# A change to a kernel

A Trainium2 kernel in raw Bass. Each change is traced through the code before it is run; then its result is given, and at the end why.

## The inputs

From the reference program:

~~~python
kernel_name = 'mk_xattn_ffn_d1_seqx_r4_fd9c96'
~~~

The reference program's inputs, by name, type and shape:

~~~text
x: float32 [4, 512, 512]
ctx_2048: float32 [4, 512, 512]
mask_BxSx4224_bf0: bool [4, 512, 1056]
L0_xattn_wq: float32 [512, 512]
L0_xattn_wk: float32 [512, 512]
L0_xattn_wv: float32 [512, 512]
L0_xattn_wo: float32 [512, 512]
L0_ffn_gate_w: float32 [64, 512]
L0_ffn_gate_up_proj: float32 [64, 512, 384]
L0_ffn_down_proj: float32 [64, 192, 512]
L0_ffn_shared_gate_w: float32 [384, 512]
L0_ffn_shared_up_w: float32 [384, 512]
L0_ffn_shared_down_w: float32 [512, 384]
~~~

## The kernel

This version passes the check below. Parts that the changes do not touch are left out, as marked.

~~~python
from contextlib import ExitStack
import numpy as np
import concourse.bass as bass
from concourse import mybir
F32 = mybir.dt.float32
F32R = mybir.dt.float32r
BF16 = mybir.dt.bfloat16
I32 = mybir.dt.int32
U32 = mybir.dt.uint32
ALU = mybir.AluOpType
ACT = mybir.ActivationFunctionType
AX = mybir.AxisListType
P = 128
B, S, D = 4, 512, 512
T = B * S
C = D // P
NT = S // P
KV = 2 * S
E, K, CAP = 64, 6, 128
I = 192
SI = 2 * I
EPS = 1e-5
SCALE = float(D) ** -0.5
ROWS = T + CAP
OVER = float(1 << 20)
BANKS = 4
FIRST = [("xnT", i) for i in range(NT)] + [("q", m) for m in range(C)] + [("k", m) for m in range(C)] + [("v", 0)]
def groups_of(more):
    nxt = more * 1
    return (
        [("pT", n) for n in range(6)] + [("v", 1), ("pT", 6), ("pT", 7), ("v", 2), ("v", 3)]
        + [("av", 0), ("av", 1)] + [("xnT", 0), ("xnT", 1)] * nxt + [("av", 2), ("av", 3)]
        + [("xnT", 2), ("xnT", 3)] * nxt + [("wo", i) for i in range(NT)]
        + [("q", 0), ("q", 1)] * nxt + [("x2T", i) for i in range(NT)] + [("q", 2), ("q", 3)] * nxt
        + ([("logitsT", 0), ("k", 0), ("logits", 0), ("k", 1), ("k", 2), ("k", 3), ("v", 0), ("pos", 0), ("pos", 1)]
           if more else [("logits", 0), ("logits", 1), ("pos", 0), ("tab", 0), ("tabw", 0)])
    )
GROUPS = {"first": FIRST, True: groups_of(True), False: groups_of(False)}
PER = len(GROUPS[True])
assert PER % BANKS == 0
AT = {key: {name: n for n, name in enumerate(groups)} for key, groups in GROUPS.items()}
SPLIT = {key: [g for g in groups if g[0] in ("xnT", "q", "k", "v", "pT", "av", "x2T")]
         for key, groups in GROUPS.items()}
SPLIT_AT = {key: {name: n for n, name in enumerate(groups)} for key, groups in SPLIT.items()}
FIRST_ITEMS = ["gate", "wq'", "wk'", "ctxT'", "wv'"]
ITEMS = ["ctx", "wo", "ctxT'", "wq'", "wk'", "wv'"]
LAST_ITEMS = ["ctx", "wo", "sg", "su", "sd"]
WSLOT = {"wq'": 0, "wk'": 1, "wv'": 0, "wo": 1}
def place(b, key, group):
    return AT[key][group] if key == "first" else len(FIRST) + b * PER + AT[key][group]
def split_place(b, key, group):
    if key == "first":
        return SPLIT_AT[key][group]
    return len(SPLIT["first"]) + b * len(SPLIT[True]) + SPLIT_AT[key][group]
def item_index(key, name):
    if key == "first":
        return FIRST_ITEMS.index(name)
    return len(FIRST_ITEMS) + (ITEMS if key else LAST_ITEMS).index(name)
def item_place(b, key, name):
    return item_index(key, name) + (0 if key == "first" else b * len(ITEMS))
def wait_alone(eng, sem, value, passed):
    eng.wait_ge(sem, value)
    eng.sem_inc(passed, 1)
def attention_and_router(nc, ctx, sem, t, table, x2_rows, second_sum, x2T_kept, kept):
    def sb(name, shape, dt=F32):
        return ctx.enter_context(nc.sbuf_tensor(name, shape, dt))
    def pair(name, shape):
        return sb(name + "_hi", shape, F32R), sb(name + "_lo", shape, F32R)
    ident, slot, rows, own = kept.ident, kept.slot, kept.rows, kept.own
    stage = sb("stage", [P, 2, C * D])
    w = pair("w", [P, 2, C * D])
    gate = sb("gate", [P, C, 2, E], F32R)
# ... lines 73 to 91 left out
    before = sb("before", [P, P], BF16)
    ones = sb("ones", [P, P], BF16)
    iota_e = sb("iota_e", [P, E])
    half = sb("half", [P, NT])
# ... lines 96 to 116 left out
    earlier = sb("earlier", [P, NT + 1, E], BF16)
# ... lines 118 to 121 left out
    def plain(h):
        return h.bitcast(F32)
    def three(operand):
        return tuple(h[:, 0:3, :] for h in operand)
    kept.sg, kept.su = [tuple(h[:, 0:3, :].rearrange("p c n -> p (c n)") for h in k) for k in (kT, ctxT)]
    kept.sd = three(xnT)
    kept.shidT = tuple(h[:, C:C + 3, :] for h in pT)
    kept.x2T = {0: v, 1: v, 2: x2T, 3: x2T}
# ... lines 130 to 134 left out
    bank = ctx.enter_context(nc.psum_tensor("bank", [P, BANKS, 512], F32))
    scores = ctx.enter_context(nc.psum_tensor("scores", [P, 2, KV], F32))
# ... lines 137 to 174 left out
    kept.idx_ready = sem("idx_ready")
    kept.routed = sem("routed")
    kept.x2T_loaded = [sem("x2T_loaded0"), sem("x2T_loaded1")]
    kept.x2_stored, kept.base_stored, kept.pads_stored = x2_stored, base_stored, pads_stored
    kept.item_low, kept.shared_split = item_low, item_place(B - 1, False, "sd") + 1 + 2
    kept.attended = place(B - 1, False, ("av", C - 1)) + 1
    kept.rows_ready, kept.slots_free = rows_ready, slots_free
    kept.sum_cleared = sem("sum_cleared")
    kept.group_full, kept.projected = group_full, place(B - 1, False, ("wo", NT - 1)) + 1
# ... lines 184 to 189 left out
    def flat(operand):
        return tuple(h[:, :, :].rearrange("p c n -> p (c n)") for h in operand)
    def weight(name):
        return tuple(h[:, WSLOT[name], :].rearrange("p (c n) -> p c n", n=D) for h in w)
    def item_dest(name):
        if name in WSLOT:
            return tuple(h[:, WSLOT[name], :] for h in w)
        if name == "gate":
            return gate[:, :, 0, :], gate[:, :, 1, :]
        if name in ("sg", "su"):
            return kept.sg if name == "sg" else kept.su
        if name == "sd":
            return tuple(h.rearrange("p c n -> p (c n)") for h in kept.sd)
        return flat({"ctxT'": ctxT, "ctx": cx}[name])
    def item_stage(key, name):
        to = stage[:, item_index(key, name) % 2, :]
        if name == "gate":
            return to[:, 0:C * E].rearrange("p (c e) -> p c e", e=E)
        return to[:, 0:3 * D] if name in ("sg", "su", "sd") else to
    def split_dest(group):
        kind, n = group
        if kind in ("xnT", "x2T"):
            return tuple(h[:, :, n * P:(n + 1) * P] for h in (xnT if kind == "xnT" else x2T))
        if kind == "pT":
            i, c = n // 2, (n % 2) * 4
            return tuple(h[:, c:c + 4, i * P:(i + 1) * P] for h in pT)
        to = {"q": qT, "k": kT, "v": v, "av": qT}[kind]
        return tuple(h[:, n:n + 1, :] for h in to)
    def bank_of(key, group):
        return bank[:, (AT[key][group] + (0 if key == "first" else len(FIRST))) % BANKS, :]
    def split_source(key, group):
        inner = P if group[0] in ("xnT", "x2T", "pT") else 512
        return bank_of(key, group).rearrange("p (c n) -> p c n", n=inner)
# ... lines 223 to 283 left out
    def gpsimd(pool):
        steps = [0]
        def link(ins):
            steps[0] += 1
            ins.then_inc(pool_step, 1)
            pool.wait_ge(pool_step, steps[0])
# ... lines 290 to 313 left out
        def first_norm(n):
            pool.wait_ge(var_ready, n + 1)
            pool.tensor_tensor(rstd[:, :], veps[:, :], half[:, :], ALU.pow).then_inc(rstd_ready, 1)
        def body(b, more):
            for i in range(NT):
# ... lines 319 to 345 left out
    def scalar(act, two):
        def high_item(b, key, name):
            n = item_index(key, name)
            loads = n // 2 + 1 if key == "first" else b * (len(ITEMS) // 2) + n // 2 + 1
            act.wait_ge(stage_loaded[n % 2], loads * 16)
            act.activation(item_dest(name)[0], item_stage(key, name), ACT.Copy).then_inc(item_high, 1)
        def after(b, key, group):
            act.wait_ge(group_full, place(b, key, group) + 1)
        def high(b, key, group):
            after(b, key, group)
            act.activation(split_dest(group)[0], split_source(key, group), ACT.Copy).then_inc(high_done, 1)
        def exp(b, i):
            act.wait_ge(negmax_ready, b * NT + i + 1)
            act.activation(pbuf[:, i % 2, :], scores[:, i % 2, :], ACT.Exp,
                           bias=negmax[:, i:i + 1], scale=SCALE,
                           accum_out=rowsum[:, i:i + 1]).then_inc(exp_done, 1)
        def body(b, more):
            def h(*groups):
                for group in groups:
                    high(b, more, group)
# ... lines 366 to 385 left out
            else:
                high_item(b, more, "sd")
                act.wait_ge(group_full, kept.projected)
                two.act_weights(act, 0, 2)
                two.act_silu(act, 0)
            if more:
                h(("q", 0), ("q", 1))
            h(*[("x2T", i) for i in range(NT)])
            if not more:
                two.act_high(act, 0)
                two.act_silu(act, 1)
            if more:
                high_item(b, more, "wk'")
                h(("q", 2), ("q", 3))
                high_item(b, more, "wv'")
                h(("k", 0))
            act.wait_ge(negtop_ready, b + 1)
# ... lines 403 to 410 left out
                    h(("k", 1))
            if not more:
                act.wait_ge(hot_ready, 1)
                for i in range(NT):
                    act.activation(hot_tok[:, i * K:(i + 1) * K, :], hot[:, i * K:(i + 1) * K, :], ACT.Copy,
                                   scale=value[:, i:i + 1]).then_inc(hot_tok_ready, 1)
                two.act_silu(act, 2)
                two.act_high(act, 1)
                two.act_high(act, 2)
                act.wait_ge(hot_w_made, 1)
                for n in range(2):
                    act.activation(hot_w[n][:, :, 0, :], hot[:, n * 2 * K:(n + 1) * 2 * K, :],
                                   ACT.Copy).then_inc(hot_w_high, 1)
            if more:
                h(("k", 2), ("k", 3))
            if more:
                h(("v", 0))
                act.wait_ge(x2_stored, (b + 1) * 16 * NT)
                exp(b + 1, 0)
                exp(b + 1, 1)
        for name in ("gate", "wq'"):
            high_item(0, "first", name)
        for i in range(NT):
# ... lines 434 to 448 left out
    def vector(dve, two):
        LINKS = 38
# ... lines 451 to 453 left out
        def link(ins, alone=False):
            step[0] += 1
            ins.then_inc(vec_step, 1)
            if batch[0] is None:
                first[0] = step[0]
                dve.wait_ge(vec_step, step[0])
            elif alone:
                wait_alone(dve, vec_step, batch[0] * LINKS + first[0] + step[0], passed)
            else:
                dve.wait_ge(vec_step, batch[0] * LINKS + first[0] + step[0])
        def low_item(b, key, name):
            dve.wait_ge(item_high, item_place(b, key, name) + 1)
            hi, lo = item_dest(name)
            dve.tensor_tensor(lo, item_stage(key, name), hi.bitcast(F32),
                              ALU.subtract).then_inc(item_low, 1)
        def low(b, key, group):
            dve.wait_ge(high_done, split_place(b, key, group) + 1)
            hi, lo = split_dest(group)
            dve.tensor_tensor(lo, split_source(key, group), hi.bitcast(F32),
                              ALU.subtract).then_inc(group_taken, 1)
        def layernorm_stats(by_tile=False):
            for i in range(NT):
                if by_tile:
                    dve.wait_ge(x_tile_loaded[i], 16)
                last = dve.bn_stats(stats[:, i, :], xn[:, i, :])
            link(last, alone=True)
            for i in range(NT):
                last = dve.bn_aggr(mv[:, i, :], stats[:, i, :])
            link(last)
            dve.tensor_scalar(veps[:, :], mv[:, :, 1], EPS, None, ALU.add).then_inc(var_ready, 1)
        def layernorm_apply():
            for i in range(NT):
                dve.tensor_scalar(xn[:, i, :], xn[:, i, :], mv[:, i, 0:1], rstd[:, i:i + 1],
                                  ALU.subtract, ALU.mult).then_inc(xn_ready, 1)
        def maximum(b, i):
            dve.wait_ge(scores_full, b * NT + i + 1)
            link(dve.reduce_max(mx[:, i:i + 1], scores[:, i % 2, :], AX.X))
            dve.tensor_scalar(negmax[:, i:i + 1], mx[:, i:i + 1], -SCALE, None,
                              ALU.mult).then_inc(negmax_ready, 1)
        def last_routes(b, after):
            products = kept.products
            tmp = products[0][:, 0:3 * E].rearrange("p (a e) -> p a e", e=E)
            two.dve_hid(dve, 0)
            two.dve_weights(dve, 0, 1)
            two.dve_low(dve, 0)
            two.dve_weights(dve, 1, 2)
            low_logits = products[3][:, 0:2 * E].rearrange("p (i e) -> p i e", e=E)
            for n in range(2):
                tiles = (2 * n, 2 * n + 1)
                after(("logits", n))
                sides = bank_of(False, ("logits", n))[:, 0:4 * E].rearrange("p (i h e) -> p i h e", h=2, e=E)
                link(dve.tensor_copy(low_logits, sides[:, :, 1, :]))
# ... lines 506 to 509 left out
            link(last)
            dve.tensor_scalar(negtop[:, :], top8[:, :, 0], -1.0, None, ALU.mult).then_inc(negtop_ready, 1)
            for i in range(NT):
                last = dve.max_index(arg8[:, i, :], top8[:, i, :], logits[:, i, :])
# ... lines 514 to 521 left out
            third = [products[k][:, 0:NT * E].rearrange("p (i e) -> p i e", e=E) for k in range(3)]
            for k in range(3):
                last = dve.tensor_tensor(third[k], hot_of[:, :, 2 * k, :], hot_of[:, :, 2 * k + 1, :], ALU.add)
            link(last)
            link(dve.tensor_tensor(chosen[:, :, :], third[0], third[1], ALU.add))
            dve.tensor_tensor(chosen_b[:, :, :], chosen[:, :, :], third[2], ALU.add).then_inc(chosen_ready, 1)
            two.dve_hid(dve, 1)
            after(("pos", 0))
            pos = bank_of(False, ("pos", 0))[:, 0:NT * E].rearrange("p (i e) -> p i e", e=E)
            for i in range(NT):
                last = dve.tensor_tensor(products[i][:, 0:K * E].rearrange("p (k e) -> p k e", e=E), hot_of[:, i, :, :],
                                         pos[:, i, :].unsqueeze(1).to_broadcast([P, K, E]), ALU.mult)
            link(last)
            dve.nop().then_inc(group_taken, 1)
# ... lines 536 to 538 left out
            link(last)
            for i in range(NT):
                dve.tensor_tensor(at_slot[i // 2][:, (i % 2) * K:(i % 2 + 1) * K, :],
                                  iota_s.unsqueeze(1).to_broadcast([P, K, CAP]),
                                  posk[:, i, :].unsqueeze(2).to_broadcast([P, K, CAP]),
                                  ALU.is_equal).then_inc(slots_hot, 1)
            two.dve_low(dve, 1)
            dve.wait_ge(kept.tab_loaded, 16)
            after(("tab", 0))
            added = bank_of(False, ("tab", 0))[:, 0:E]
            dve.scalar_tensor_tensor(out=tmp[:, 0, :], in0=added, scalar=0.0,
                                     in1=own[:, 0:1].to_broadcast([P, E]), op0=ALU.not_equal, op1=ALU.mult)
            link(dve.tensor_tensor(tmp[:, 1, :], added, kept.tab[:, :, 0], ALU.add))
            link(dve.tensor_tensor(kept.idx_all[:, 0:E], tmp[:, 1, :], tmp[:, 0, :], ALU.subtract))
            dve.nop().then_inc(group_taken, 1)
            dve.nop().then_inc(kept.idx_ready, 1)
            two.dve_hid(dve, 2)
            two.dve_low(dve, 2)
            dve.wait_ge(router_exp, (b + 1) * 2 * NT)
            link(dve.reciprocal(einv[:, :], esum[:, :]))
            link(dve.tensor_tensor(weight_k[:, :, :], e8[:, :, 0:K], einv[:, :].unsqueeze(2).to_broadcast([P, NT, K]),
                                   ALU.mult))
            dve.wait_ge(hot_tok_ready, NT)
            link(dve.tensor_tensor(hot, hot, weight_k[:, :, :].rearrange("p i k -> p (i k)").unsqueeze(2)
                                   .to_broadcast([P, NT * K, E]), ALU.mult))
            dve.nop().then_inc(hot_w_made, 1)
            for n in range(2):
# ... lines 566 to 575 left out
        def body(b, more):
            step[0] = 0
            batch[0] = b
            def after(group):
                dve.wait_ge(group_full, place(b, more, group) + 1)
            def l(*groups):
                for group in groups:
                    low(b, more, group)
            def second_norm(i):
                dve.wait_ge(rstd_ready, b * (NT + 1) + 1 + (1 if more else 0) + i + 1)
                dve.tensor_scalar(x2[:, i, :], res[:, i, :], mv2[:, i, 0:1], rstd2[:, i:i + 1],
                                  ALU.subtract, ALU.mult).then_inc(x2_ready, 1)
            maximum(b, 2)
            l(*[("pT", n) for n in range(4)])
# ... lines 590 to 656 left out
            link(last)
            dve.tensor_scalar(negtop[:, :], top8[:, :, 0], -1.0, None, ALU.mult).then_inc(negtop_ready, 1)
            for i in range(NT):
                last = dve.max_index(arg8[:, i, :], top8[:, i, :], logits[:, i, :])
# ... lines 661 to 732 left out
    def tensor(pe, two):
        def cols(n, width=P):
            return slice(n * width, (n + 1) * width)
        ALL = slice(None)
        def project(b, key, *groups):
            for group in groups:
                kind, m = group
                wt = weight("w" + kind + "'")
                claim(b, key, group)
                if kind == "v":
                    terms = [(at(xnT, ALL, c, cols(m)), at(wt, ALL, c, ALL)) for c in range(C)]
                else:
                    terms = [(at(wt, ALL, c, cols(m)), at(xnT, ALL, c, ALL)) for c in range(C)]
                chain(key, group, terms)
        def at(operand, *index):
            return tuple(h[index] for h in operand)
        def claim(b, key, group):
            pe.wait_ge(group_taken, place(b, key, group) + 1)
        def taken(b, key, group):
            pe.wait_ge(group_taken, place(b, key, group) + 1 + BANKS)
        def item(b, key, name):
            pe.wait_ge(item_low, item_place(b, key, name) + 1 + 2)
        def chain(key, group, terms):
            for n, (still, moving) in enumerate(terms):
                last = product(pe, bank_of(key, group), still, moving, n == 0, n == len(terms) - 1)
            last.then_inc(group_full, 1)
        def transposes(b, key, group, source):
            claim(b, key, group)
            for j in range(4):
                last = pe.transpose(bank_of(key, group)[:, cols(j)], source[:, cols(j)], ident[:, :])
            last.then_inc(group_full, 1)
        def scores_of(b, i):
            if i >= 2:
                pe.wait_ge(exp_done, b * NT + i - 1)
            for half_, keys in ((0, ctxT), (1, kT)):
                for c in range(C):
                    last = product(pe, scores[:, i % 2, cols(half_, S)], at(qT, ALL, c, cols(i)),
                                   at(keys, ALL, c, ALL), c == 0, c == C - 1)
            last.then_inc(scores_full, 1)
        def last_routes(b):
            two.pe_gate(pe, 1)
            for n in range(2):
                claim(b, False, ("logits", n))
                for i in (2 * n, 2 * n + 1):
                    taken(b, False, ("x2T", i))
                    for c in range(C):
                        sides = gate[:, c, :, :].rearrange("p h e -> p (h e)")
                        out = bank_of(False, ("logits", n))[:, cols(i % 2, 2 * E)]
                        pe.matmul(out, x2T[0][:, c, cols(i)], sides, start=c == 0, stop=False)
                        last = pe.matmul(out, x2T[1][:, c, cols(i)], sides, start=False, stop=c == C - 1)
                last.then_inc(group_full, 1)
            two.pe_up(pe, 1)
            pe.wait_ge(chosen_ready, b + 1)
            claim(b, False, ("pos", 0))
            for i in range(NT):
                pos = bank_of(False, ("pos", 0))[:, cols(i, E)]
                pe.matmul(pos, ones[:, :], earlier[:, 0, :], start=True, stop=False)
                for o in range(i):
                    pe.matmul(pos, ones[:, :], chosen_b[:, o, :], start=False, stop=False)
                last = pe.matmul(pos, before[:, :], chosen_b[:, i, :], start=False, stop=True)
            last.then_inc(group_full, 1)
            two.pe_gate(pe, 2)
            two.pe_up(pe, 2)
            claim(b, False, ("tab", 0))
            pe.wait_ge(hot_tok_ready, NT)
            for i in range(NT):
                pe.wait_ge(slots_hot, i + 1)
                for k in range(K):
                    a = i * K + k
                    last = pe.matmul(bank_of(False, ("tab", 0))[:, 0:E], at_slot[i // 2][:, a % (2 * K), :],
                                     hot_tok[:, a, :], start=a == 0, stop=a == NT * K - 1)
            last.then_inc(group_full, 1)
            two.pe_gate(pe, 3)
            two.pe_up(pe, 3)
            two.pe_prologue(pe)
            claim(b, False, ("tabw", 0))
            for a in range(NT * K):
                n = a // (2 * K)
                if a % (2 * K) == 0:
                    pe.wait_ge(hot_w_ready, n + 1)
                last = pe.matmul(bank_of(False, ("tabw", 0))[:, 0:2 * E], at_slot[n][:, a % (2 * K), :],
                                 hot_w[n][:, a % (2 * K), :, :].rearrange("p h e -> p (h e)"),
                                 start=a == 0, stop=a == NT * K - 1)
            last.then_inc(group_full, 1)
        def body(b, more):
            def pT_of(i):
                pe.wait_ge(exp_done, b * NT + i + 1)
                for n in (2 * i, 2 * i + 1):
                    transposes(b, more, ("pT", n), pbuf[:, i % 2, cols(n % 2, 512)])
            def next_xnT(*tiles):
                for i in tiles:
                    pe.wait_ge(xn_ready, (b + 1) * NT + i + 1)
                    transposes(b, more, ("xnT", i), xn[:, i, :])
# ... lines 826 to 858 left out
                taken(b, more, ("xnT", NT - 1))
                item(b, more, "wq'")
                project(b, more, ("q", 0), ("q", 1))
            if not more:
                item(b, more, "sd")
                two.pe_gate(pe, 0)
                two.pe_up(pe, 0)
            for i in range(NT):
                pe.wait_ge(x2_ready, b * NT + i + 1)
                transposes(b, more, ("x2T", i), x2[:, i, :])
            if not more:
                last_routes(b)
                return
# ... lines 872 to 918 left out
    return Programs(sync, gpsimd, scalar, vector, tensor)
def product(pe, out, still, moving, first, last):
    pe.matmul(out, still[0], moving[0], start=first, stop=False)
    pe.matmul(out, still[0], moving[1], start=False, stop=False)
    return pe.matmul(out, still[1], moving[0], start=False, stop=last)
GU = C * 2 * I
HP = 2 * P
RING = 3
EO = 4
PAIRS = [(b, m) for b in (0, B - 1, *range(1, B - 1)) for m in range(3)]
LEAD_PAIRS = 4
LEAD_TILES = 2
TILES_OF = {b: [(b, i) for i in range(NT)] for b in range(B)}
def shared_events():
    events = []
    for b in (0, B - 1, *range(1, B - 1)):
        for n, pair in enumerate(PAIRS):
            if pair[0] == b and n >= LEAD_PAIRS:
                events += [("gate", n), ("up", n)]
        events += [("down", tile) for tile in TILES_OF[b]]
    return [e for e in events if e[0] != "down" or e[1] not in TILES_OF[0][:LEAD_TILES]]
EVENT_AT, BEGUN_AT = {}, {}
# ... lines 941 to 945 left out
EVENT_STEP = {event: step for step, event in EVENT_AT.items()}
SETS = [("shared", tile) for tile in TILES_OF[0][:LEAD_TILES]]
# ... lines 948 to 951 left out
SET_NO = {what: r for r, what in enumerate(SETS)}
assert len(SETS) == E + T // P and len(SETS) % 2 == 0
PIECES = [("gu", 0, 0), ("gu", 0, 1), ("gu", 1, 0), ("gu", 1, 1), ("dn", 0, 0), ("gu", 2, 0), ("gu", 2, 1),
          ("dn", 1, 0), ("gu", 3, 0), ("gu", 3, 1), ("dn", 2, 0)]
LEAD = len(PIECES)
# ... lines 957 to 959 left out
PIECE_NO = {piece: n for n, piece in enumerate(PIECES)}
def experts(nc, ctx, sem, t, table, x2_rows, second_sum, x2T_kept, kept):
    def sb(name, shape, dt=F32):
        return ctx.enter_context(nc.sbuf_tensor(name, shape, dt))
    KB = 256
    gu_raw = sb("gu_raw", [P, RING, GU])
    dn_raw = [sb(f"dn_raw{n}", [P, 2 * D]) for n in range(2)]
    gu = [(sb(f"gu_hi{n}", [P, GU], F32R), sb(f"gu_lo{n}", [P, GU], F32R)) for n in range(2)]
# ... lines 968 to 976 left out
    silu = sb("silu", [P, 2, KB])
# ... lines 978 to 980 left out
    kept.products = products
    xg = sb("xg", [P, 3, D])
    hid = sb("hid", [P, 2, HP])
# ... lines 984 to 986 left out
    xgT = sb("xgT_hi", [P, 2, D], F32R), sb("xgT_lo", [P, 2, D], F32R)
    dn_raw.append(sb("dn_raw2", [P, 2 * D]))
    ident, tab, idx_all = kept.ident, kept.tab, kept.idx_all
    ps_hidT = ctx.enter_context(nc.psum_tensor("ps_hidT", [P, 512], F32))
    ps_xgT = ctx.enter_context(nc.psum_tensor("ps_xgT", [P, 512], F32))
    ps_dn = ctx.enter_context(nc.psum_tensor("ps_dn", [P, 2, 512], F32))
    ps_gu = ctx.enter_context(nc.psum_tensor("ps_gu", [P, 2, 512], F32))
    ps_sh = ctx.enter_context(nc.psum_tensor("ps_sh", [P, 2, 512], F32))
    gu_loaded = [[sem(f"gu_loaded{n}_{part}") for part in range(2)] for n in range(RING)]
    dn_loaded = [sem(f"dn_loaded{n}") for n in range(RING)]
    gathered = [sem(f"gathered{n}") for n in range(3)]
    weights_high = sem("weights_high")
    weights_split = sem("weights_split")
    xgT_full = sem("xgT_full")
    xgT_high = sem("xgT_high")
    xgT_low = sem("xgT_low")
    gu_full = sem("gu_full")
    silu_ready = sem("silu_ready")
    hid_made = sem("hid_made")
# ... lines 1006 to 1008 left out
    sgate_full = sem("sgate_full")
    sup_full = sem("sup_full")
    ssilu_ready = sem("ssilu_ready")
    shid_made = sem("shid_made")
# ... lines 1013 to 1017 left out
    summed = sem("summed")
    def half(part):
        return slice(part * GU // 2, (part + 1) * GU // 2)
    def cols(n, width=P):
        return slice(n * width, (n + 1) * width)
    def pair_banks(n):
        return ps_gu if n in (0, 2) else ps_sh
    def banks_before(n):
        return max(0, n - 2) if n < LEAD_PAIRS else n - 1
    def load_gu(sp, n):
        for part in range(2):
            if n >= RING:
                sp.wait_ge(weights_split, PIECE_NO["gu", n - RING, part] + 1)
            sp.dma_start(gu_raw[:, n % RING, half(part)], t["gate_up"][n][:, half(part)]
                         ).then_inc(gu_loaded[n % RING][part], 16)
    def load_dn(sp, n):
        to = dn_raw[n % RING]
        if n >= RING:
            sp.wait_ge(weights_split, PIECE_NO["dn", n - RING, 0] + 1)
        sp.dma_start(to[:, 0:D], t["down"][n][0:P, :]).then_inc(dn_loaded[n % RING], 16)
        sp.dma_start(to[0:I - P, D:2 * D], t["down"][n][P:I, :]).then_inc(dn_loaded[n % RING], 16)
    def load_x2T(sp, b):
        for h in range(2):
            to = kept.x2T[b][h].rearrange("p c n -> p (c n)") if b >= 2 else \
                kept.x2T[b][h][:, :, :].rearrange("p c n -> p (c n)")
            sp.dma_start(to.bitcast(F32), x2T_kept[b, h]).then_inc(kept.x2T_loaded[b // 2], 16)
    def before_last_rows(sp):
        sp.wait_ge(kept.slots_free, B)
        sp.dma_start(tab[:, :, :].rearrange("p e b -> p (e b)"),
                     table.rearrange("(s e) b -> s (e b)", s=CAP)).then_inc(kept.tab_loaded, 16)
        sp.wait_ge(kept.group_full, kept.attended)
        load_x2T(sp, 0)
        sp.wait_ge(kept.item_low, kept.shared_split)
        load_gu(sp, 0)
        load_dn(sp, 0)
        load_gu(sp, 1)
        load_gu(sp, 2)
# ... lines 1055 to 1076 left out
    def gpsimd(pool):
        def index(what):
            kind, n = what
            n = n if kind == "expert" else E + n[0] * NT + n[1]
            return bass.IndirectOffsetOnAxis(ap=idx_all[:, n:n + 1], axis=0)
        def gather(e):
            if e >= E:
                return
            if e >= 3:
                pool.wait_ge(xgT_full, e - 2)
            pool.indirect_dma_start(out=xg[:, e % 3, :], out_offset=None, in_=x2_rows,
                                    in_offset=index(("expert", e))).then_inc(gathered[e % 3], 16)
        def add_rows(what):
            r = SET_NO[what]
            if r >= 2:
                pool.wait_ge(added[r % 2], r // 2 * 16)
            pool.wait_ge(eo_ready, r + 1)
            pool.indirect_dma_start(out=(t["out"], second_sum)[r % 2], out_offset=index(what),
                                    in_=eo[r % EO], in_offset=None,
                                    compute_op=ALU.add).then_inc(added[r % 2], 16)
        pool.wait_ge(kept.x2_stored, 16 * NT * B)
        pool.wait_ge(kept.base_stored, 16 * NT * (B + 1))
        pool.wait_ge(kept.idx_ready, 1)
        for e in range(3):
            gather(e)
# ... lines 1102 to 1115 left out
        pool.dma_start(t["out"][0:T, :], second_sum[0:T, :],
                       accum_op=ALU.add, max_dma_last_dim=4 * 2048).then_inc(summed, 16)
        pool.wait_ge(summed, 16)
    def act_weights(act, first, past):
        for kind, n, part in PIECES[first:past]:
            if kind == "gu":
                act.wait_ge(gu_loaded[n % RING][part], n // RING * 16 + 16)
                act.activation(gu[n % RING][0][:, half(part)], gu_raw[:, n % RING, half(part)],
                               ACT.Copy).then_inc(weights_high, 1)
            else:
                act.wait_ge(dn_loaded[n % RING], n // RING * 32 + 32)
                hi, raw = dn[n % RING][0], dn_raw[n % RING]
                act.activation(hi[:, 0:D], raw[:, 0:D], ACT.Copy)
                act.activation(hi[0:I - P, D:2 * D], raw[0:I - P, D:2 * D], ACT.Copy).then_inc(weights_high, 1)
    def act_silu(act, n):
        act.wait_ge(sgate_full, n + 1)
        if n >= 2:
            act.wait_ge(shid_made, n - 1)
        act.activation(ssilu[n % 2], pair_banks(n)[:, 0, :], ACT.Silu).then_inc(ssilu_ready, 1)
    def act_high(act, n):
        act.wait_ge(shid_made, n + 1)
        act.activation(kept.shidT[0][:, n % 3, :], shid[n % 2], ACT.Copy).then_inc(shidT_high, 1)
    def scalar(act):
        def high_xgT(e):
            act.wait_ge(xgT_full, e + 1)
            act.activation(xgT[0][:, e % 2, :], ps_xgT[:, :], ACT.Copy).then_inc(xgT_high, 1)
        def high_hidT(e):
            act.wait_ge(hidT_full, e + 1)
            act.activation(hidT[0][:, e % 2, :], ps_hidT[:, 0:HP], ACT.Copy).then_inc(hidT_high, 1)
        def gate(e):
            act.wait_ge(gu_full, e + 1)
            act.activation(silu[:, e % 2, 0:I], ps_gu[:, e % 2, 0:I], ACT.Silu).then_inc(silu_ready, 1)
        def out_rows(what):
            r = SET_NO[what]
            act.wait_ge(dn_full, r + 1)
            if r >= EO:
                act.wait_ge(added[r % 2], (r // 2 - 1) * 16)
            scale = tab[:, what[1], 1:2] if what[0] == "expert" else 1.0
            act.activation(eo[r % EO], ps_dn[:, r % 2, :], ACT.Copy, scale=scale).then_inc(eo_ready, 1)
        act_silu(act, 3)
        high_xgT(0)
        out_rows(("shared", (0, 0)))
        act.wait_ge(kept.routed, 1)
        act_weights(act, 2, 4)
        high_xgT(1)
        act_weights(act, 4, 5)
        gate(0)
        high_xgT(2)
        out_rows(("shared", (0, 1)))
        act_weights(act, 5, 7)
        gate(1)
        high_xgT(3)
        high_hidT(0)
        act_weights(act, 7, LEAD)
        def step(e):
            kind, n = EVENT_AT[e - 1] if e - 1 in EVENT_AT else (None, None)
# ... lines 1172 to 1194 left out
    def subtract(dve, lo, x, hi):
        return dve.tensor_tensor(lo, x, hi.bitcast(F32), ALU.subtract)
    def dve_weights(dve, first, past):
        for kind, n, part in PIECES[first:past]:
            dve.wait_ge(weights_high, PIECE_NO[kind, n, part] + 1)
            if kind == "gu":
                hi, lo = gu[n % RING]
                subtract(dve, lo[:, half(part)], gu_raw[:, n % RING, half(part)],
                         hi[:, half(part)]).then_inc(weights_split, 1)
            else:
                (hi, lo), raw = dn[n % RING], dn_raw[n % RING]
                subtract(dve, lo[:, :], raw[:, 0:D], hi[:, 0:D])
                subtract(dve, hi[I - P:P, D:2 * D], raw[0:I - P, D:2 * D],
                         hi[0:I - P, D:2 * D]).then_inc(weights_split, 1)
    def dve_hid(dve, n):
        dve.wait_ge(ssilu_ready, n + 1)
        dve.wait_ge(sup_full, n + 1)
        if n >= 2:
            dve.wait_ge(shidT_high, n - 1)
        dve.tensor_tensor(shid[n % 2], ssilu[n % 2], pair_banks(n)[:, 1, :],
                          ALU.mult).then_inc(shid_made, 1)
    def dve_low(dve, n):
        dve.wait_ge(shidT_high, n + 1)
        subtract(dve, kept.shidT[1][:, n % 3, :], shid[n % 2],
                 kept.shidT[0][:, n % 3, :]).then_inc(shidT_low, 1)
    def low_xgT(dve, e):
        dve.wait_ge(xgT_high, e + 1)
        subtract(dve, xgT[1][:, e % 2, :], ps_xgT[:, :], xgT[0][:, e % 2, :]).then_inc(xgT_low, 1)
    def dve_prologue(dve):
        low_xgT(dve, 0)
        dve_hid(dve, 3)
    def vector(dve):
        def low_hidT(e):
            dve.wait_ge(hidT_high, e + 1)
            subtract(dve, hidT[1][:, e % 2, :], ps_hidT[:, 0:HP], hidT[0][:, e % 2, :]).then_inc(hidT_low, 1)
        def up(e):
            dve.wait_ge(silu_ready, e + 1)
            dve.tensor_tensor(hid[:, e % 2, 0:I], silu[:, e % 2, 0:I], ps_gu[:, e % 2, I:2 * I], ALU.mult)
            dve.tensor_tensor(hid[:, e % 2, I:HP], silu[:, e % 2, P:I], ps_gu[:, e % 2, I + P:2 * I],
                              ALU.mult).then_inc(hid_made, 1)
        dve_weights(dve, 2, 4)
        low_xgT(dve, 1)
        dve_weights(dve, 4, 5)
        up(0)
        low_xgT(dve, 2)
        dve_weights(dve, 5, 7)
        up(1)
        low_xgT(dve, 3)
        low_hidT(0)
        dve_weights(dve, 7, PIECE_NO["gu", 3, 0] + 1)
        def step(e):
            kind, n = EVENT_AT[e - 1] if e - 1 in EVENT_AT else (None, None)
            if kind == "up":
                dve_hid(dve, n)
            if e + 3 < E:
                dve_weights(dve, PIECE_NO["gu", e + 3, 1], PIECE_NO["gu", e + 3, 1] + 1)
            if e + 2 < E:
                dve_weights(dve, PIECE_NO["dn", e + 2, 0], PIECE_NO["dn", e + 2, 0] + 1)
            if e + 1 < E:
                low_hidT(e + 1)
            if (kind, n) == ("down", TILES_OF[0][-1]):
                dve_low(dve, 3)
            if e + 4 < E:
                dve_weights(dve, PIECE_NO["gu", e + 4, 0], PIECE_NO["gu", e + 4, 0] + 1)
            if e + 2 < E:
                up(e + 2)
            if e + 4 < E:
                low_xgT(dve, e + 4)
            if kind == "up":
                dve_low(dve, n)
        for e in range(E):
            step(e)
    def pe_half(pe, n, side, full, chunks=(0, C)):
# ... lines 1268 to 1270 left out
        if side == 0 and chunks[0] == 0:
            if b != B - 1 and m == 0:
                pe.wait_ge(kept.x2T_loaded[b // 2], 64 if b == 1 else 32)
            if banks_before(n):
                pe.wait_ge(shid_made, banks_before(n))
        w = (kept.sg, kept.su)[side]
        for c in range(*chunks):
            last = product(pe, out, [h[:, c * SI + m * P:c * SI + (m + 1) * P] for h in w],
                           [h[:, c, :] for h in x], c == 0, c == C - 1)
        if chunks[1] == C:
            last.then_inc(full, 1)
    def pe_gate(pe, n, chunks=(0, C)):
        pe_half(pe, n, 0, sgate_full, chunks)
    def pe_up(pe, n, chunks=(0, C)):
        pe_half(pe, n, 1, sup_full, chunks)
    def shared_down(pe, tile):
        b, i = tile
        r = SET_NO["shared", tile]
        if i == 0:
            pe.wait_ge(shidT_low, max(n for n, pair in enumerate(PAIRS) if pair[0] == b) + 1)
        if r >= 2:
            pe.wait_ge(eo_ready, r - 1)
        for m in range(3):
            last = product(pe, ps_dn[:, r % 2, :], [h[:, m, cols(i)] for h in kept.shidT],
                           [h[:, m, :] for h in kept.sd], m == 0, m == 2)
        last.then_inc(dn_full, 1)
    def rows(pe, e):
        pe.wait_ge(gathered[e % 3], e // 3 * 16 + 16)
        if e:
            pe.wait_ge(xgT_low, e)
        for c in range(C):
            last = pe.transpose(ps_xgT[:, cols(c)], xg[:, e % 3, cols(c)], ident[:, :])
        last.then_inc(xgT_full, 1)
    def pe_prologue(pe):
        rows(pe, 0)
        shared_down(pe, (0, 0))
    def tensor(pe):
        def gate_up(e):
            pe.wait_ge(xgT_low, e + 1)
            pe.wait_ge(weights_split, PIECE_NO["gu", e, 1] + 1)
            if e < 2:
                pe.wait_ge(shid_made, 3)
            else:
                pe.wait_ge(hid_made, e - 1)
            w = [h[:, :] for h in gu[e % RING]]
            for c in range(C):
                last = product(pe, ps_gu[:, e % 2, 0:2 * I], [h[:, e % 2, cols(c)] for h in xgT],
                               [h[:, cols(c, 2 * I)] for h in w], c == 0, c == C - 1)
            last.then_inc(gu_full, 1)
        def transpose_hidden(e):
            pe.wait_ge(hid_made, e + 1)
            if e:
                pe.wait_ge(hidT_low, e)
            for c in range(2):
                last = pe.transpose(ps_hidT[:, cols(c)], hid[:, e % 2, cols(c)], ident[:, :])
            last.then_inc(hidT_full, 1)
        def down(e):
            r = SET_NO["expert", e]
            pe.wait_ge(hidT_low, e + 1)
            pe.wait_ge(weights_split, PIECE_NO["dn", e, 0] + 1)
            pe.wait_ge(eo_ready, r - 1)
            out = ps_dn[:, r % 2, :]
            (h_hi, h_lo), (w_hi, w_lo) = [h[:, e % 2, :] for h in hidT], dn[e % RING]
            product(pe, out, (h_hi[:, 0:P], h_lo[:, 0:P]), (w_hi[:, 0:D], w_lo[:, :]), True, False)
            pe.matmul(out, h_hi[:, P:HP], w_hi[:, D:2 * D], start=False, stop=False)
            pe.matmul(out, h_lo[:, P:HP], w_hi[:, D:2 * D], start=False, stop=True).then_inc(dn_full, 1)
        rows(pe, 1)
        gate_up(0)
        rows(pe, 2)
        shared_down(pe, (0, 1))
        gate_up(1)
        rows(pe, 3)
        pe.wait_ge(kept.routed, 1)
        transpose_hidden(0)
        def step(e):
            down(e)
            if e + 1 < E:
                transpose_hidden(e + 1)
            if e + 2 < E:
                gate_up(e + 2)
            if e + 4 < E:
                rows(pe, e + 4)
            (kind, n), chunks = (None, None), (0, C // 2)
            if e in BEGUN_AT:
                kind, n = BEGUN_AT[e]
            elif e in EVENT_AT:
                (kind, n), chunks = EVENT_AT[e], (C // 2, C)
            if kind == "gate":
                pe_gate(pe, n, chunks)
            elif kind == "up":
                pe_up(pe, n, chunks)
            elif kind == "down":
                shared_down(pe, n)
        for e in range(E):
            step(e)
    two = Programs(sync, gpsimd, scalar, vector, tensor)
    two.before_last_rows = before_last_rows
    two.act_weights, two.act_silu, two.act_high = act_weights, act_silu, act_high
    two.dve_weights, two.dve_hid, two.dve_low, two.dve_prologue = dve_weights, dve_hid, dve_low, dve_prologue
    two.pe_gate, two.pe_up, two.pe_prologue = pe_gate, pe_up, pe_prologue
    return two
class Programs:
    def __init__(self, sync, gpsimd, scalar, vector, tensor):
        self.sync, self.gpsimd, self.scalar, self.vector, self.tensor = sync, gpsimd, scalar, vector, tensor
class Kept:
    pass
def build(nc, t):
    table = nc.dram_tensor("table", (E * CAP, 2), F32, kind="Internal").ap()
    x2_rows = nc.dram_tensor("x2_rows", (ROWS, D), F32, kind="Internal").ap()
    second_sum = nc.dram_tensor("second_sum", (ROWS, D), F32, kind="Internal").ap()
    x2T_kept = nc.dram_tensor("x2T_kept", (B - 1, 2, P, C * S), F32, kind="Internal").ap()
    with ExitStack() as ctx:
        def sem(name):
            return ctx.enter_context(nc.semaphore(name))
        kept = Kept()
        kept.ident = ctx.enter_context(nc.sbuf_tensor("ident", [P, P], F32))
        kept.own = ctx.enter_context(nc.sbuf_tensor("own", [P, T // P], F32))
        kept.slot = ctx.enter_context(nc.sbuf_tensor("slot", [P, NT, K], I32))
        kept.rows = ctx.enter_context(nc.sbuf_tensor("rows", [P, NT, K, 2], F32))
        kept.tab = ctx.enter_context(nc.sbuf_tensor("tab", [P, E, 2], F32))
        kept.idx_all = ctx.enter_context(nc.sbuf_tensor("idx_all", [P, E + T // P], I32))
        kept.tab_loaded = sem("tab_loaded")
# ... lines 1393 to 1398 left out
            def _(sp):
                one.sync(sp, two.before_last_rows)
                two.sync(sp)
            @block.gpsimd
            def _(pool):
                one.gpsimd(pool)
                two.gpsimd(pool)
            @block.scalar
            def _(act):
                one.scalar(act, two)
                two.scalar(act)
            @block.vector
            def _(dve):
                one.vector(dve, two)
                two.vector(dve)
            @block.tensor
            def _(pe):
                one.tensor(pe, two)
                two.tensor(pe)
def kernel(x, ctx_2048, mask_BxSx4224_bf0, L0_xattn_wq, L0_xattn_wk, L0_xattn_wv, L0_xattn_wo,
# ... lines 1419 to 1422 left out
    def chunked(w):
        n = w.shape[1]
        return np.ascontiguousarray(w.reshape(-1, P, n).transpose(1, 0, 2).reshape(P, -1))
    def arr(a):
        return np.asarray(a)
# ... lines 1428 to 1445 left out
    t = {name: nc.dram_tensor(name + "_in", a.shape, mybir.dt.from_np(a.dtype), kind="ExternalInput").ap()
         for name, a in arrays.items()}
    t["out"] = nc.dram_tensor("out_rows", (ROWS, D), F32, kind="ExternalOutput").ap()
# ... lines 1449 to 1452 left out
~~~

## The check

Each version is built for the chip and then run in the instruction-level simulator with its race detector on. The run must end, and the outputs must be finite and agree with the reference within bounds. A version can fail by a data race, a semaphore race, a deadlock, NaN or inf, wrong values, a read of memory that it has not written, or a refusal by the build. The simulator fills memory that was never written with NaN and refuses most reads of bytes that still belong to an earlier tile.

## Change 1, to the kernel above

~~~diff
--- before.py
+++ after.py
@@ -393,7 +393,6 @@
             h(*[("x2T", i) for i in range(NT)])
             if not more:
                 two.act_high(act, 0)
-                two.act_silu(act, 1)
             if more:
                 high_item(b, more, "wk'")
                 h(("q", 2), ("q", 3))
@@ -414,6 +413,7 @@
                 for i in range(NT):
                     act.activation(hot_tok[:, i * K:(i + 1) * K, :], hot[:, i * K:(i + 1) * K, :], ACT.Copy,
                                    scale=value[:, i:i + 1]).then_inc(hot_tok_ready, 1)
+                two.act_silu(act, 1)
                 two.act_silu(act, 2)
                 two.act_high(act, 1)
                 two.act_high(act, 2)
@@ -421,6 +421,8 @@
                 for n in range(2):
                     act.activation(hot_w[n][:, :, 0, :], hot[:, n * 2 * K:(n + 1) * 2 * K, :],
                                    ACT.Copy).then_inc(hot_w_high, 1)
+                act.wait_ge(kept.idx_ready, 1)
+                two.act_weights(act, 2, 4)
             if more:
                 h(("k", 2), ("k", 3))
             if more:
@@ -496,7 +498,6 @@
             two.dve_hid(dve, 0)
             two.dve_weights(dve, 0, 1)
             two.dve_low(dve, 0)
-            two.dve_weights(dve, 1, 2)
             low_logits = products[3][:, 0:2 * E].rearrange("p (i e) -> p i e", e=E)
             for n in range(2):
                 tiles = (2 * n, 2 * n + 1)
@@ -525,7 +526,7 @@
             link(last)
             link(dve.tensor_tensor(chosen[:, :, :], third[0], third[1], ALU.add))
             dve.tensor_tensor(chosen_b[:, :, :], chosen[:, :, :], third[2], ALU.add).then_inc(chosen_ready, 1)
-            two.dve_hid(dve, 1)
+            two.dve_weights(dve, 1, 2)
             after(("pos", 0))
             pos = bank_of(False, ("pos", 0))[:, 0:NT * E].rearrange("p (i e) -> p i e", e=E)
             for i in range(NT):
@@ -542,7 +543,7 @@
                                   iota_s.unsqueeze(1).to_broadcast([P, K, CAP]),
                                   posk[:, i, :].unsqueeze(2).to_broadcast([P, K, CAP]),
                                   ALU.is_equal).then_inc(slots_hot, 1)
-            two.dve_low(dve, 1)
+            two.dve_hid(dve, 1)
             dve.wait_ge(kept.tab_loaded, 16)
             after(("tab", 0))
             added = bank_of(False, ("tab", 0))[:, 0:E]
@@ -552,6 +553,7 @@
             link(dve.tensor_tensor(kept.idx_all[:, 0:E], tmp[:, 1, :], tmp[:, 0, :], ALU.subtract))
             dve.nop().then_inc(group_taken, 1)
             dve.nop().then_inc(kept.idx_ready, 1)
+            two.dve_low(dve, 1)
             two.dve_hid(dve, 2)
             two.dve_low(dve, 2)
             dve.wait_ge(router_exp, (b + 1) * 2 * NT)
@@ -770,7 +772,7 @@
                                    at(keys, ALL, c, ALL), c == 0, c == C - 1)
             last.then_inc(scores_full, 1)
         def last_routes(b):
-            two.pe_gate(pe, 1)
+            two.pe_up(pe, 0)
             for n in range(2):
                 claim(b, False, ("logits", n))
                 for i in (2 * n, 2 * n + 1):
@@ -781,6 +783,7 @@
                         pe.matmul(out, x2T[0][:, c, cols(i)], sides, start=c == 0, stop=False)
                         last = pe.matmul(out, x2T[1][:, c, cols(i)], sides, start=False, stop=c == C - 1)
                 last.then_inc(group_full, 1)
+            two.pe_gate(pe, 1)
             two.pe_up(pe, 1)
             pe.wait_ge(chosen_ready, b + 1)
             claim(b, False, ("pos", 0))
@@ -862,7 +865,6 @@
             if not more:
                 item(b, more, "sd")
                 two.pe_gate(pe, 0)
-                two.pe_up(pe, 0)
             for i in range(NT):
                 pe.wait_ge(x2_ready, b * NT + i + 1)
                 transposes(b, more, ("x2T", i), x2[:, i, :])
@@ -992,7 +994,7 @@
     ps_dn = ctx.enter_context(nc.psum_tensor("ps_dn", [P, 2, 512], F32))
     ps_gu = ctx.enter_context(nc.psum_tensor("ps_gu", [P, 2, 512], F32))
     ps_sh = ctx.enter_context(nc.psum_tensor("ps_sh", [P, 2, 512], F32))
-    gu_loaded = [[sem(f"gu_loaded{n}_{part}") for part in range(2)] for n in range(RING)]
+    gu_loaded = [sem(f"gu_loaded{n}") for n in range(RING)]
     dn_loaded = [sem(f"dn_loaded{n}") for n in range(RING)]
     gathered = [sem(f"gathered{n}") for n in range(3)]
     weights_high = sem("weights_high")
@@ -1025,11 +1027,9 @@
     def banks_before(n):
         return max(0, n - 2) if n < LEAD_PAIRS else n - 1
     def load_gu(sp, n):
-        for part in range(2):
-            if n >= RING:
-                sp.wait_ge(weights_split, PIECE_NO["gu", n - RING, part] + 1)
-            sp.dma_start(gu_raw[:, n % RING, half(part)], t["gate_up"][n][:, half(part)]
-                         ).then_inc(gu_loaded[n % RING][part], 16)
+        if n >= RING:
+            sp.wait_ge(weights_split, PIECE_NO["gu", n - RING, 1] + 1)
+        sp.dma_start(gu_raw[:, n % RING, :], t["gate_up"][n]).then_inc(gu_loaded[n % RING], 16)
     def load_dn(sp, n):
         to = dn_raw[n % RING]
         if n >= RING:
@@ -1119,7 +1119,8 @@
     def act_weights(act, first, past):
         for kind, n, part in PIECES[first:past]:
             if kind == "gu":
-                act.wait_ge(gu_loaded[n % RING][part], n // RING * 16 + 16)
+                if part == 0:
+                    act.wait_ge(gu_loaded[n % RING], n // RING * 16 + 16)
                 act.activation(gu[n % RING][0][:, half(part)], gu_raw[:, n % RING, half(part)],
                                ACT.Copy).then_inc(weights_high, 1)
             else:
@@ -1155,11 +1156,10 @@
         act_silu(act, 3)
         high_xgT(0)
         out_rows(("shared", (0, 0)))
+        gate(0)
+        high_xgT(1)
         act.wait_ge(kept.routed, 1)
-        act_weights(act, 2, 4)
-        high_xgT(1)
         act_weights(act, 4, 5)
-        gate(0)
         high_xgT(2)
         out_rows(("shared", (0, 1)))
         act_weights(act, 5, 7)
@@ -1220,25 +1220,25 @@
     def low_xgT(dve, e):
         dve.wait_ge(xgT_high, e + 1)
         subtract(dve, xgT[1][:, e % 2, :], ps_xgT[:, :], xgT[0][:, e % 2, :]).then_inc(xgT_low, 1)
+    def up(dve, e):
+        dve.wait_ge(silu_ready, e + 1)
+        dve.tensor_tensor(hid[:, e % 2, 0:I], silu[:, e % 2, 0:I], ps_gu[:, e % 2, I:2 * I], ALU.mult)
+        dve.tensor_tensor(hid[:, e % 2, I:HP], silu[:, e % 2, P:I], ps_gu[:, e % 2, I + P:2 * I],
+                          ALU.mult).then_inc(hid_made, 1)
     def dve_prologue(dve):
         low_xgT(dve, 0)
         dve_hid(dve, 3)
+        dve_weights(dve, 2, 4)
+        up(dve, 0)
+        low_xgT(dve, 1)
     def vector(dve):
         def low_hidT(e):
             dve.wait_ge(hidT_high, e + 1)
             subtract(dve, hidT[1][:, e % 2, :], ps_hidT[:, 0:HP], hidT[0][:, e % 2, :]).then_inc(hidT_low, 1)
-        def up(e):
-            dve.wait_ge(silu_ready, e + 1)
-            dve.tensor_tensor(hid[:, e % 2, 0:I], silu[:, e % 2, 0:I], ps_gu[:, e % 2, I:2 * I], ALU.mult)
-            dve.tensor_tensor(hid[:, e % 2, I:HP], silu[:, e % 2, P:I], ps_gu[:, e % 2, I + P:2 * I],
-                              ALU.mult).then_inc(hid_made, 1)
-        dve_weights(dve, 2, 4)
-        low_xgT(dve, 1)
         dve_weights(dve, 4, 5)
-        up(0)
         low_xgT(dve, 2)
         dve_weights(dve, 5, 7)
-        up(1)
+        up(dve, 1)
         low_xgT(dve, 3)
         low_hidT(0)
         dve_weights(dve, 7, PIECE_NO["gu", 3, 0] + 1)
@@ -1257,7 +1257,7 @@
             if e + 4 < E:
                 dve_weights(dve, PIECE_NO["gu", e + 4, 0], PIECE_NO["gu", e + 4, 0] + 1)
             if e + 2 < E:
-                up(e + 2)
+                up(dve, e + 2)
             if e + 4 < E:
                 low_xgT(dve, e + 4)
             if kind == "up":
@@ -1301,22 +1301,24 @@
         for c in range(C):
             last = pe.transpose(ps_xgT[:, cols(c)], xg[:, e % 3, cols(c)], ident[:, :])
         last.then_inc(xgT_full, 1)
+    def gate_up(pe, e):
+        pe.wait_ge(xgT_low, e + 1)
+        pe.wait_ge(weights_split, PIECE_NO["gu", e, 1] + 1)
+        if e < 2:
+            pe.wait_ge(shid_made, 3)
+        else:
+            pe.wait_ge(hid_made, e - 1)
+        w = [h[:, :] for h in gu[e % RING]]
+        for c in range(C):
+            last = product(pe, ps_gu[:, e % 2, 0:2 * I], [h[:, e % 2, cols(c)] for h in xgT],
+                           [h[:, cols(c, 2 * I)] for h in w], c == 0, c == C - 1)
+        last.then_inc(gu_full, 1)
     def pe_prologue(pe):
         rows(pe, 0)
         shared_down(pe, (0, 0))
+        gate_up(pe, 0)
+        rows(pe, 1)
     def tensor(pe):
-        def gate_up(e):
-            pe.wait_ge(xgT_low, e + 1)
-            pe.wait_ge(weights_split, PIECE_NO["gu", e, 1] + 1)
-            if e < 2:
-                pe.wait_ge(shid_made, 3)
-            else:
-                pe.wait_ge(hid_made, e - 1)
-            w = [h[:, :] for h in gu[e % RING]]
-            for c in range(C):
-                last = product(pe, ps_gu[:, e % 2, 0:2 * I], [h[:, e % 2, cols(c)] for h in xgT],
-                               [h[:, cols(c, 2 * I)] for h in w], c == 0, c == C - 1)
-            last.then_inc(gu_full, 1)
         def transpose_hidden(e):
             pe.wait_ge(hid_made, e + 1)
             if e:
@@ -1334,11 +1336,9 @@
             product(pe, out, (h_hi[:, 0:P], h_lo[:, 0:P]), (w_hi[:, 0:D], w_lo[:, :]), True, False)
             pe.matmul(out, h_hi[:, P:HP], w_hi[:, D:2 * D], start=False, stop=False)
             pe.matmul(out, h_lo[:, P:HP], w_hi[:, D:2 * D], start=False, stop=True).then_inc(dn_full, 1)
-        rows(pe, 1)
-        gate_up(0)
         rows(pe, 2)
         shared_down(pe, (0, 1))
-        gate_up(1)
+        gate_up(pe, 1)
         rows(pe, 3)
         pe.wait_ge(kept.routed, 1)
         transpose_hidden(0)
@@ -1347,7 +1347,7 @@
             if e + 1 < E:
                 transpose_hidden(e + 1)
             if e + 2 < E:
-                gate_up(e + 2)
+                gate_up(pe, e + 2)
             if e + 4 < E:
                 rows(pe, e + 4)
             (kind, n), chunks = (None, None), (0, C // 2)
~~~

### Trace

1. Hunks in order.
 - ACT `body`: `act_silu(act, 1)` moves from behind `act_high(act, 0)` to behind the `hot_tok` activations. It reads `ps_sh[:, 0]` and writes `ssilu[1]`.
 - ACT: `wait_ge(kept.idx_ready, 1)` and `act_weights(act, 2, 4)` are added after `hot_w`. They write the high half of `gu[1]`.
 - DVE `last_routes`: `dve_weights(1, 2)` moves to after `chosen_ready`. `dve_hid(1)` moves from after `chosen_ready` to after the `slots_hot` loop. `dve_low(1)` moves to after `idx_ready`.
 - PE: `pe_up(0)` moves behind the x2T transposes, and `pe_gate(1)` behind the logits.
 - Loads: `gu_loaded` becomes one semaphore per ring slot, with one whole-row DMA. `act_weights` waits only at part 0.
 - `gate(0)`, `high_xgT(1)`, `up(0)`, `low_xgT(1)`, `gate_up(0)` and `rows(1)` move ahead of the `kept.routed` or tabw work.
 - `up` and `gate_up` gain an engine argument.

2. PE order at pair 0. `pe_gate(0)`, four x2T transposes, `pe_up(0)`, logits. `dve_hid(0)` waits `ssilu_ready` 1 and `sup_full` 1. The transposes depend on `x2_ready`, which DVE produced in `body` before its `last_routes`. `pe_up(0)` has no wait of its own, since `side == 0` guards them. ACT's `act_silu(0)` needs `sgate_full` 1 only. No cycle here.

3. Load semaphore. For n = 0, 1, 2 there is no wait, and the increment brings `gu_loaded[n]` to 16. For n = 3, slot 0, SP waits `weights_split >= PIECE_NO["gu", 0, 1] + 1` = 2, meaning both halves of gu 0 are split. ACT waits 3 // 3 * 16 + 16 = 32. For n = 63, slot 0, the value is 21 * 16 + 16 = 352. Only one DMA per slot is in flight, because load n+3 waits for the split of n, which follows ACT's wait. Part 1 follows part 0 on the same ACT queue, so its wait is covered. PIECES starts with (gu 0 0), (gu 0 1), (gu 1 0), (gu 1 1), so DVE's calls (0,1), (1,2), (2,4), (4,5) keep the order of increments.

4. Pair banks: `pair_banks(n)` is `ps_gu` for 0 and 2, and `ps_sh` otherwise. Pair 2 must not overwrite `ps_gu` before `dve_hid(0)` has read it. `banks_before(2)` = max(0, 0) = 0, so `pe_half` does not wait on `shid_made`. PE reaches `pe_gate(2)` after `wait_ge(chosen_ready, b + 1)`. DVE increments that after `dve_hid(0)`, followed by `dve_low(0)`, which waits for `shidT_high` 1, which needs `shid_made` 1. So pair 2 is ordered in both versions.

5. Pair 3 reuses `ps_sh`, last filled by pair 1. `banks_before(3)` = max(0, 1) = 1, so `pe_gate(3)` waits `shid_made >= 1`, which pair 0 already meets. What then orders it after the readers of pair 1, `act_silu(1)` and `dve_hid(1)`? Before the change, `dve_hid(1)` stood ahead of the `slots_hot` increments. PE waits `slots_hot` 1 to 4 in the tab loop, before `pe_gate(3)`. `dve_hid(1)` itself waits `ssilu_ready` 2, so ACT's read was covered too, with the linked vector steps in between.

6. After the change the DVE order is: `chosen_ready`, `dve_weights(1, 2)`, pos, four `slots_hot` increments, then `dve_hid(1)`. PE waits in turn on `chosen_ready`, the pos claim, the tab claim, `hot_tok_ready` 4 and `slots_hot` 4. All are signalled before `dve_hid(1)`. ACT increments `hot_tok_ready` 4 before `act_silu(1)`. Does a claim help? `claim` of tab 0 asks `group_taken >= place + 1`. `taken` for the same group asks BANKS more, so a claim covers the group four places earlier, an x2T group, and says nothing of pair 1.

7. So after the tab matmuls PE runs `pe_gate(3)`, writing `ps_sh[:, 0]`. ACT's `act_silu(1)` may still be reading `pair_banks(1)[:, 0, :]`. `pe_up(3)` then writes `ps_sh[:, 1]`. It has no wait (`side` is 1), while DVE's `dve_hid(1)` reads `pair_banks(1)[:, 1, :]`. `dve_hid(1)` stands ahead of DVE's `after(("tab", 0))`, but that is DVE waiting for PE and gives PE nothing. The Trainium skill's page "PSUM — Partial Sum Buffer" says two engines on one bank and quadrant together are a collision, and asks for a semaphore guard by bank. Three lines of `pe_half` are left out; the printed `banks_before` wait is its bank guard, and the diff leaves it alone.

8. Remaining places: deadlock. ACT runs silu 1, silu 2, high 1 (`shid_made` 2), high 2 (`shid_made` 3), `hot_w_made`, hot_w, `idx_ready`. DVE runs hid 1, the tab work, `idx_ready`, low 1, hid 2, low 2, `hot_w_made`. Each wait looks back to something produced earlier, so no cycle forms.
 `gate_up(0)` waits `xgT_low` 1, `weights_split` 2 and `shid_made` 3. It precedes tabw and `kept.routed`, and ACT's `gate(0)` now precedes the `routed` wait as well. `up(0)` gets `silu_ready` 1 and `low_xgT(1)` gets `xgT_high` 2 without `routed`. These close.

9. Early write of `gu[1]` and `hid[:, 0]`: lines 968 to 986, which may alias scratch, are left out, so nothing is concluded. `gate_up(0)` writes `ps_gu[:, 0]` after `shid_made` 3, which covers pair 2's readers.

10. Weighing. The order graph lacks any edge from pair 1's reads of `ps_sh` to pair 3's writes. This holds on every schedule as a missing order, and a race detector should report it. If it went unseen, the values could still survive, since the tab matmuls take time. The forecast is a data race on `ps_sh`, PE against ACT or DVE.

Verdict before the run: it fails with a data race (chance of passing: 6 in 100).

### Result

The version failed with a data race.

~~~text
PsumBankConflict: PSUM bank conflict (core 0): PE WRITE(ps_sh) and the earlier Activation READ(ps_sh) both use PSUM bank 6, partitions 0-31, and nothing orders them: the earlier instruction is Activation instruction #213 and engine PE is only synchronized with Activation instructions through #212.
Prior Instruction I-1789 : ACT Activation wait:S[sgate_full]>=2 out=[dt.float32@ssilu1_set:[[512, 128], [1, 512]]] in=[dt.float32@ps_sh_set:[[1024, 128], [1, 512]], 0, 1, 0] func=ActivationFunctionType.Silu  update:S[ssilu_ready]++1
Current Instruction I-5890 :  PE Matmult wait:S[shid_made]>=1 out=[dt.float32@ps_sh_set:[[1024, 128], [1, 512]]] in=[dt.float32r@pT_hi_set:[[4096, 128], [1, 512]], dt.float32r@kT_hi_set:[[2048, 128], [1, 128]]] start_tensor_calc=True stop_tensor_calc=False tile_size=(128, 128) tile_position=(0, 0) 
~~~

## Trying a fix

Steps 5 to 7 found this fault: I-5890 is `pe_gate(3)`, waiting `shid_made` >= 1, and I-1789 is `act_silu(1)`, both on `ps_sh`. Pair n needs pair n - 2 consumed, so `banks_before` must give n - 1: 1 for pair 2, 2 for pair 3.

~~~diff
--- before.py
+++ after.py
@@ -1026,5 +1026,5 @@
         return ps_gu if n in (0, 2) else ps_sh
     def banks_before(n):
-        return max(0, n - 2) if n < LEAD_PAIRS else n - 1
+        return max(0, n - 1)
     def load_gu(sp, n):
         if n >= RING:
~~~

`shid_made` 2 comes from `dve_hid(1)`, which itself waited for `ssilu_ready` 2, so both readers of pair 1 precede pair 3. That instruction needs only `pe_up(1)` and `act_silu(1)`, neither behind `pe_gate(3)`, so no cycle appears. Pair 2's new wait is met before `chosen_ready`; later pairs keep their counts. The main risk is the early writes of `gu[1]` and `hid`, whose possible aliases lie in left-out lines. Chance of passing: 82 in 100.

The patched version passed the check.

The run confirms the wait count; the patched version was not run on a chip. It cures the fault and keeps the whole change. Pair 2's new wait adds order that step 4 had. "Pair n needs pair n - 2 consumed" holds for pairs 2 and 3; from 4 on all share `ps_sh`. "Needs only" is false too: `dve_hid(1)` also stands behind `after(("pos", 0))`, whose group PE fills before `pe_gate(3)`, so there is still no cycle. The aliases were a guess.

## Why change 1 failed

The deciding rule is the check's: two engines use one PSUM bank on overlapping partitions, and nothing orders them. In the passing kernel the `banks_before` wait of `pe_gate(3)` did not cover this pair either: `dve_hid(dve, 1)` stood before the four `slots_hot` increments that PE takes in its tab loop. The Trainium skill's page "PSUM — Partial Sum Buffer" adds that a TensorE write while ScalarE accesses the same bank and quadrant raises `PSUM_COLLISION`, and the reader mostly gets wrong data. A chip would be harmed whenever the two overlap in time.

The trace in hindsight. The forecast was right. Steps 5 to 7 decided it, and they hold. Recounted, `gu_loaded` reaches 32 for n = 3 and 352 for n = 63, and the claim of tab 0 covers the last x2T group. One detail is false: step 9 says that lines 968 to 986 are left out, but lines 977 and 981 to 983 are printed, among them `hid = sb("hid", [P, 2, HP])`; this does not touch the forecast. Step 2 rests partly on left-out lines of `body`, for the order of `x2_ready`, and step 8 on left-out lines of the vector program, for the place where `dve_prologue` is called; steps 7 and 9 name theirs. The message settles that the left-out lines of `pe_half` add no guard here. The DVE read that step 7 also named is a second race of the same cause, not reported by the first run; the patched version orders it through `shid_made` 2. The run of the patched version also bears out step 8, which found no deadlock.

To carry over. When a reader of a shared PSUM bank is moved later on its engine, recompute the writer's own semaphore threshold for that bank, and list which unrelated waits had been ordering the two before the move.
